# A change to a kernel

A Trainium2 kernel in raw Bass. Each change is traced through the code before it is run; then its result is given, and at the end why.

## The inputs

From the reference program:

~~~python
kernel_name = 'mk_early_fusion_embed_d2_tok_img256_r4_675be0'
~~~

The reference program's inputs, by name, type and shape:

~~~text
x: float32 [4, 64, 64, 64]
x_txt: int32 [4, 32]
L0_tok_conv1_w: float32 [16, 64]
L0_tok_conv1_b: float32 [16]
L0_tok_bn_gamma: float32 [16]
L0_tok_bn_beta: float32 [16]
L0_tok_bn_mean: float32 [16]
L0_tok_bn_var: float32 [16]
L0_tok_conv2_w: float32 [9, 16]
L0_tok_conv2_b: float32 [9]
L0_txt_A_w: float32 [8000, 64]
L0_txt_C_w: float32 [8000, 64]
L0_txt_U_w: float32 [8000, 64]
L0_txt_ln_g: float32 [64]
L0_txt_ln_b: float32 [64]
L0_txt_W: float32 [64, 64]
L0_txt_b: float32 [64]
L0_attn_gamma: float32 [64]
L0_attn_beta: float32 [64]
L0_attn_Wq: float32 [64, 256]
L0_attn_Wk: float32 [64, 256]
L0_attn_Wv: float32 [64, 256]
L0_attn_Wg: float32 [64, 256]
L0_attn_bg: float32 [256]
L0_attn_Wo: float32 [256, 64]
L0_attn_bo: float32 [64]
L0_ffn_router_w: float32 [8, 64]
L0_ffn_w1: float32 [8, 64, 64]
L0_ffn_b1: float32 [8, 64]
L0_ffn_w2: float32 [8, 64, 64]
L0_ffn_b2: float32 [8, 64]
L1_attn_W_Q: float32 [64, 64]
L1_attn_W_K: float32 [64, 64]
L1_attn_W_V: float32 [64, 64]
L1_ffn_Wg: float32 [64, 8]
L1_ffn_bg: float32 [8]
L1_ffn_bias: float32 [8]
L1_ffn_W1: float32 [8, 64, 128]
L1_ffn_b1: float32 [8, 128]
L1_ffn_W2: float32 [8, 128, 64]
L1_ffn_b2: float32 [8, 64]
~~~

## The kernel

This version passes the check below. Parts that the changes do not touch are left out, as marked.

~~~python
from contextlib import ExitStack
import numpy as np
import concourse.bass as bass
from concourse import mybir
F32 = mybir.dt.float32
F32R = mybir.dt.float32r
I32 = mybir.dt.int32
U32 = mybir.dt.uint32
ALU = mybir.AluOpType
ACT = mybir.ActivationFunctionType
X = mybir.AxisListType.X
P = 128
B, C, HH, WW = 4, 64, 64, 64
D = 64
TXT = 32
L = C * HH + TXT
NT = (L + P - 1) // P
TG = 3
NG = NT // TG
# ... lines 20 to 24 left out
E = 8
GAMMA = 0.96875
# ... lines 27 to 34 left out
def steps(eng, step):
    step(0, 0, 1, 2)
    with eng.Fori(0, (NG - 3) // 2) as i:
        for u in (0, 1):
            step(2 * i + 1 + u, 1 - u, 2 * i + 2 + u, 2 * i + 3 + u)
    step(NG - 2, 1, NG - 1, None)
    step(NG - 1, 0, None, None)
def late(g, n):
    return not isinstance(g, int) or g >= n
def build(nc, a, out, wd_dram):
    with ExitStack() as ctx:
        top = ctx
        def sb(name, shape, dt=F32, where=None):
            return (where or ctx).enter_context(nc.sbuf_tensor(name, shape, dt))
        def sem(name):
            return ctx.enter_context(nc.semaphore(name))
        hid = sb("hid", [P, B, NT, D])
# ... lines 52 to 66 left out
        lnbuf = sb("lnbuf", [P, 3, 2, GW])
        cen, sq, zz = lnbuf[:, 0], lnbuf[:, 1], lnbuf[:, 2]
        sems = {}
        def S(name):
            if name not in sems:
                sems[name] = sem(name)
            return sems[name]
        const_ready = S("const_ready")
        def grp(g):
            return hid[:, :, bass.ds(g * TG, TG) if not isinstance(g, int) else slice(g * TG, g * TG + TG), :]
        def four(x):
            return x.rearrange("p (b t d) -> p b t d", b=B, t=TG)
        def three(x):
            return x.rearrange("p (b t) -> p b t", b=B)
        def bc(x, n):
            return x.unsqueeze(3).to_broadcast([P, B, TG, n])
        embed = ExitStack()
        XW = WW + 2
        with embed:
            rows = sb("rows", [P, 2, 3, CP, XW], F32, embed)
            xch = sb("xch", [P, HH * WW], F32, embed)
            xch2 = lnbuf[:, :, :, :].rearrange("p a b n -> p (a b n)")[:, 0:HH * WW]
            yact = sb("yact", [P, 2, 512], F32, embed)
            wdT = sb("wdT", [P, 2, 512], F32, embed)
            wdyn = sb("wdyn", [P, 2, KK, WW], F32, embed)
            ring = sb("ring", [P, RING, CP, WW], F32, embed)
            pair_b = sb("pair_b", [P, CP, WW], F32, embed)
            w1c = sb("w1c", [P, 2 * CK], F32, embed)
            w2c = sb("w2c", [P, 32], F32, embed)
            w2b = sb("w2b", [P, 1], F32, embed)
            bnv = sb("bnv", [P, 10], F32, embed)
            tx = {n: sb("tx_" + n, s, F32, embed) for n, s in dict(
                a=[P, D], c=[P, D], u=[P, D], uT=[D, P], aT=[D, P], s=[P, TXT], p=[P, TXT], m=[P, 8],
                g=[P, D], b=[P, D], wT=[D, D], ob=[P, D], z=[P, D], zT=[D, P], o=[P, D], q=[P, D]).items()}
            ids = sb("tx_ids", [P, 1], I32, embed)
            idc = sb("tx_idc", [P, 2], U32, embed)
        wrB = sb("wrB", [P, 2, 2 * E], F32)
        fw1 = sb("fw1", [P, E * D], F32)
        fb1 = sb("fb1", [P, 4], F32)
        fw2 = sb("fw2", [P, 4, D], F32)
        gw1 = sb("gw1", [P, E * P], F32)
        gw1x = sb("gw1x", [P, E * P], F32)
        b1row = sb("b1row", [P, E * P], F32)
        gw2 = sb("gw2", [P, E, D], F32)
        bias2 = sb("bias2", [P, 2, 2, P], F32)
        bias2H = sb("bias2H", [P, 2, 2, P], F32R)
        bias2S = sb("bias2S", [P, 2, 2, P], F32R)
        pickH = sb("pickH", [P, 2, 2, E], F32)
        pick = sb("pick", [P, 2, E], F32)
        pickM = sb("pickM", [P, 2 * E * D], F32R)
        NQ = 5 * D
        wqk = sb("wqk", [P, NQ], F32)
        wqkH = sb("wqkH", [P, NQ], F32R)
        wqkL = sb("wqkL", [P, NQ], F32R)
# ... lines 121 to 134 stand in the diff
            prodX = sb("prodX", [P, 8, 256], F32, attn)
            part = sb("part", [P, 64], F32, attn)
# ... lines 137 to 144 stand in the diff
            return zs1[:, slot, TG * P * mc + t0:TG * P * mc + t0 + n]
        deep = ExitStack()
        with deep:
            zst = sb("zst", [P, 2, GT, 2, D], F32R, deep)
            zt = sb("zt", [P, 2, GT * P], F32R, deep)
            lg = sb("lg", [P, 12, GT * E], F32, deep)
            rt = sb("rt", [P, 8, GT], F32, deep)
            comb = sb("comb", [P, GT * E], F32, deep)
            pickZ = sb("pickZ", [P, 2 * E * P], F32R, deep)
            zc = sb("zc", [P, 4, TW], F32, deep)
            ztm = sb("ztm", [P, 2, 2, TW], F32, deep)
            tabc = sb("tabc", [P, 2, 2 * TG, 2 * D], F32, deep)
            combS = sb("combS", [P, GT, 32], F32R, deep)
            combT = sb("combT", [P, 2, TW], F32R, deep)
            experts = ExitStack()
            with experts:
                hact = sb("hact", [P, 4, 2, TW], F32, experts)
                hc = sb("hc", [P, 4, 2, TW], F32, experts)
                obuf = sb("obuf", [P, 2, TW], F32, experts)
            retain = ExitStack()
            with retain:
                rA = sb("rA", [P, 2, B, D], F32, retain)
                rB = sb("rB", [P, 2, B, D], F32, retain)
                rot = sb("rot", [P, TG, 2, B, D], F32, retain)
                val = sb("val", [P, TG, B, D], F32, retain)
                qkT = sb("qkT", [P, TG, 4, P], F32, retain)
                pmat = sb("pmat", [P, TG, B, P], F32, retain)
                state = sb("state", [P, TG, B, D], F32, retain)
                stt = sb("stt", [P, 2, D], F32, retain)
        ps = ctx.enter_context(nc.psum_tensor("ps", [P, 8, 512], F32))
        block = ctx.enter_context(nc.Block())
        A = a
        def gram_pe(pe):
            pe.wait_ge(S("txt_put"), 16 * B)
            def back(g, par):
# ... lines 180 to 186 stand in the diff
                mm.then_inc(S("z1_turned"), 1)
                for t in range(TG):
                    rows_ = TXT if isinstance(g, int) and g == NG - 1 and t == TG - 1 else P
                    for m in range(2):
                        first = isinstance(g, int) and g == 0 and t == 0
                        last = isinstance(g, int) and g == NG - 1 and t == TG - 1
                        mm = pe.matmul(ps[:, m, 0:256], z[0:rows_, t, 2 * m:2 * m + 2, :].rearrange("p b d -> p (b d)"), z[0:rows_, t, :, :],
                                       start=first, stop=last, skip_group_check=True)
# ... lines 195 to 200 stand in the diff
                    h = 64 * (t % 2)
                    mm = pe.matmul(ps[:, 4 + 2 * m + t % 2, 256 * (t // 2):256 * (t // 2) + 256], gramS[h:h + 64, t // 2, P * m:P * m + P],
                                   wk2[h:h + 64, :], start=True, stop=True, skip_group_check=True)
            mm.then_inc(S("x_ready"), 1)
            pe.wait_ge(S("part_ready"), 1)
            for s in range(B):
                h = 64 * (s % 2)
                mm = pe.matmul(ps[:, 2 + s % 2, 32 * (s // 2):32 * (s // 2) + 32], ones[h:h + 64, :], part[h:h + 64, 32 * (s // 2):32 * (s // 2) + 32],
                               start=True, stop=True, skip_group_check=True)
            mm.then_inc(S("att_ready"), 1)
            pe.wait_ge(S("gw1_in"), 16 * 2)
            for q in range(2):
                mm = pe.matmul(ps[:, 6 + q, :], ones[:, :], gw1[:, 512 * q:512 * q + 512], start=True, stop=True)
            mm.then_inc(S("w1sum_mm"), 1)
            pe.wait_ge(S("wmix_ready"), 1)
            def mix(g, par):
                for s in range(B):
                    for mc in range(2):
                        k = 2 * s + mc
                        if late(g, 1) or k >= 2:
# ... lines 221 to 233 stand in the diff
            def project(k, slot, bank):
                pe.wait_ge(S("og_ready"), 2 * k + 2)
                if not isinstance(k, int) or k >= 2:
                    pe.wait_ge(S("att_added"), k - 1)
                for t in range(TG):
                    for mc in range(2):
                        mm = pe.matmul(ps[:, 4 + bank, D * t:D * t + D], gated(slot, mc, P * t, P), wo[:, mc, :],
                                       start=(mc == 0), stop=(mc == 1), skip_group_check=True)
                mm.then_inc(S("proj_ready"), 1)
            mix(0, 0)
            with pe.Fori(1, NG) as g:
                mix(g, 0)
            project(4 * NG - 1, 1, 1)
        def ln_stats(v, ph, g, par):
            for _ in ln_stats_parts(v, ph, g, par):
                pass
        def ln_stats_parts(v, ph, g, par):
            link = chain(v, ph + "ln_v", g, 3)
            link(v.tensor_reduce(three(ln_sum[:, par]), grp(g), X, ALU.add))
            yield
            link(v.tensor_scalar(ln_mean[:, par], ln_sum[:, par], 1.0 / D, None, ALU.mult))
            v.tensor_tensor(four(cen[:, par]), grp(g), bc(three(ln_mean[:, par]), D), ALU.subtract).then_inc(S(ph + "cen_ready"), 1)
        def ln_var_v(v, ph, g, par, k1, k0):
            v.wait_ge(S(ph + "sq_ready"), g + 1)
            link = chain(v, ph + "ln_v", g, 3, start=2)
            link(v.tensor_reduce(three(ln_var[:, par]), four(sq[:, par]), X, ALU.add))
            v.tensor_scalar(ln_ve[:, par], ln_var[:, par], k1, k0, ALU.mult, ALU.add).then_inc(S(ph + "ve_ready"), 1)
        def ln_norm(v, ph, g, par):
            v.wait_ge(S(ph + "rs_ready"), g + 1)
            v.tensor_tensor(four(zz[:, par]), four(cen[:, par]), bc(three(ln_rs[:, par]), D), ALU.mult).then_inc(S(ph + "z_ready"), 1)
        def next_norms_v(v, ph):
            for g in (0, 1):
                ln_stats(v, ph, g, g)
                yield
                ln_var_v(v, ph, g, g, 1.0 / D, EPS)
                yield
            ln_norm(v, ph, 0, 0)
            yield
            ln_norm(v, ph, 1, 1)
            yield
        def first_norms_v(v, ph):
            moe_sum_v(v, ph, 0, 0)
            yield
            moe_sum_v(v, ph, 1, 1)
            yield
            yield
            yield
            moe_var_v(v, ph, 0, 0)
            yield
            yield
            moe_var_v(v, ph, 1, 1)
            yield
        def split_low(v, ph, g, par):
            v.wait_ge(S(ph + "zh_ready"), g + 1)
            v.tensor_tensor(zst[:, par, :, 1, :], zz[:, par].rearrange("p (j d) -> p j d", d=D), zst[:, par, :, 0, :].bitcast(F32),
                            ALU.subtract).then_inc(S(ph + "zl_ready"), 1)
        def chain(eng, name, g, per, start=0):
            k = [start]
            def link(ins):
                k[0] += 1
                ins.then_inc(S(name), 1)
                eng.wait_ge(S(name), g * per + k[0])
# ... lines 296 to 302 left out
        def moe_sum_v(v, ph, g, par):
            link = chain(v, ph + "sum_v", g, 1)
            link(v.tensor_reduce(three(ln_sum[:, par]), grp(g), X, ALU.add))
            v.tensor_scalar(ln_mean[:, par], ln_sum[:, par], 1.0 / D, None, ALU.mult).then_inc(S(ph + "mean_ready"), 1)
        def moe_var_v(v, ph, g, par):
# ... lines 308 to 310 left out
            v.tensor_scalar(ln_ve[:, par], ln_var[:, par], 1.0 / D, EPS, ALU.mult, ALU.add).then_inc(S(ph + "ve_ready"), 1)
        def moe_center_p(p, ph, g, par):
            p.wait_ge(S(ph + "mean_ready"), g + 1)
            p.tensor_tensor(four(cen[:, par]), grp(g), bc(three(ln_mean[:, par]), D), ALU.subtract).then_inc(S(ph + "cen_ready"), 1)
        def moe_norm_p(p, ph, g, par):
# ... lines 316 to 320 left out
            p.tensor_tensor(zk, cen[:, par].rearrange("p (h k d) -> p h k d", h=2, d=D),
                            ln_rs[:, par].rearrange("p (h k) -> p h k", h=2).unsqueeze(3).to_broadcast([P, 2, 2 * TG, D]), ALU.mult).then_inc(S(ph + "z_ready"), 1)
# ... lines 323 to 327 left out
        half = (slice(0, 64), slice(64, P))
# ... lines 329 to 363 left out
        def mix1_pe(pe):
# ... lines 365 to 420 left out
            for u in range(U - LAG, U):
                outputs(NG - 1, 0, u)
            pe.wait_ge(S("mh_added"), 2 * NG - 2)
            turn_back(pe, "m", NG - 1, 0)
            pe.wait_ge(S("mh_added"), 2 * NG - 1)
            turn_back(pe, "m", NG - 1, 1)
        def mix2_pe(pe):
# ... lines 428 to 494 left out
            pe.wait_ge(S("ret_added"), NT)
# ... lines 496 to 498 left out
            for u in range(U - 2, U):
                outputs(NG - 1, 0, u)
            pe.wait_ge(S("xh_added"), 2 * NG - 1)
            turn_back(pe, "x", NG - 1, 1)
        def ret_pe(pe):
# ... lines 504 to 511 left out
            def project(g, par, t):
# ... lines 513 to 517 left out
                for b in range(B):
                    zb = zt[:, par, P * (TG * b + t):P * (TG * b + t) + P]
                    for dst, c in ((ps[:, b // 2, 256 * (b % 2):256 * (b % 2) + 256], slice(0, 4 * D)), (ps[:, 2, D * b:D * b + D], slice(4 * D, NQ))):
                        for n, w in enumerate((wqkH, wqkL)):
                            mm = pe.matmul(dst, zb, w[:, c], start=(n == 0), stop=(n == 1), skip_group_check=True)
                mm.then_inc(S("qkv_mm"), 1)
            def turn_qk(g, t):
# ... lines 525 to 528 left out
                for pair in range(2):
                    for n in range(2):
                        mm = pe.transpose(ps[:, 4, P * (2 * pair + n):P * (2 * pair + n) + P], rot[:, t, n, 2 * pair:2 * pair + 2, :].rearrange("p b d -> p (b d)"), ident[:, :])
                mm.then_inc(S("qkT_mm"), 1)
            def scores(g, t):
                k = TG * g + t
                pe.wait_ge(S("qkT_ready"), k + 1)
                if late(g, 1) or t >= 1:
                    pe.wait_ge(S("pmat_ready"), k)
                for b in (0, 2, 1, 3):
                    h = slice(64 * (b % 2), 64 * (b % 2) + 64)
                    mm = pe.matmul(ps[:, 5 + b % 2, P * (b // 2):P * (b // 2) + P], qkT[h, t, 2 * (b // 2) + 1, :], qkT[h, t, 2 * (b // 2), :], start=True, stop=True,
                                   skip_group_check=True)
                mm.then_inc(S("score_mm"), 1)
            def outputs(k, t):
                pe.wait_ge(S("state_ready"), k + 1)
                pe.wait_ge(S("pmat_ready"), k + 1)
                for b in range(B):
                    pe.matmul(ps[:, 3, D * b:D * b + D], qkT[:, t, 2 * (b // 2), :], state[:, t, b, :], start=True, stop=False,
                              skip_group_check=True)
                    mm = pe.matmul(ps[:, 3, D * b:D * b + D], pmat[:, t, b, :], val[:, t, b, :], start=False, stop=True,
                                   skip_group_check=True)
                mm.then_inc(S("ret_mm"), 1)
            def key_values(g, t):
                k = TG * g + t
                pe.wait_ge(S("val_ready"), k + 1)
                for pair in range(2):
                    mm = pe.matmul(ps[:, 3, 256 + P * pair:256 + P * pair + P], rot[:, t, 1, 2 * pair:2 * pair + 2, :].rearrange("p b d -> p (b d)"), val[:, t, 2 * pair:2 * pair + 2, :],
                                   start=True, stop=True, skip_group_check=True)
                mm.then_inc(S("kv_mm"), 1)
            def step(g, par, ahead, far):
                for t in range(TG):
                    up = t == 1 and ahead is not None
                    if up:
                        turn(ahead, 1 - par, 0)
                    scores(g, t)
                    if up:
                        turn(ahead, 1 - par, 1)
                    if late(g, 1) or t >= 1:
                        outputs(TG * g + t - 1, (t - 1) % TG)
                    if up:
                        turn(ahead, 1 - par, 2)
                    key_values(g, t)
                    if t < TG - 1 or ahead is not None:
                        turn_qk(g if t < TG - 1 else ahead, (t + 1) % TG)
                    if t == 0:
                        project(g, par, 2)
                    elif ahead is not None:
                        project(ahead, 1 - par, t - 1)
            pe.wait_ge(S("state_zero"), 1)
            for q in range(SETS):
                turn(0, 0, q)
            project(0, 0, 0)
            turn_qk(0, 0)
            project(0, 0, 1)
# ... lines 584 to 595 stand in the diff
                if ahead is not None:
                    if late(g, 1):
                        v.wait_ge(S("z1_ready"), g)
                    ln_norm(v, "a", ahead, 1 - par)
                if far is not None:
# ... lines 601 to 607 stand in the diff
            ln_norm(v, "a", 0, 0)
            var(1, 1)
            steps(v, step)
            v.wait_ge(S("gram_mm"), NG)
# ... lines 612 to 619 stand in the diff
                                     wq2[:, :].unsqueeze(1).unsqueeze(1).to_broadcast([P, 2, 2, 256]), ALU.mult))
            v.tensor_reduce(part[:, :], prodX[:, :, :].rearrange("p m (h c) -> p (m h) c", c=HC), X, ALU.add).then_inc(S("part_ready"), 1)
            v.wait_ge(S("att_ready"), 1)
            SC = 1.0 / np.sqrt(HC) / np.sqrt(L)
            a4 = at[:, :].rearrange("p (s t h) -> p s t h", s=B, t=B)
            b4 = at2[:, :].rearrange("p (s t h) -> p s t h", s=B, t=B)
            m3 = atm[:, :].rearrange("p (s h) -> p s h", s=B)
            link(v.tensor_scalar(at[:, :].rearrange("p (q r x) -> p r q x", q=2, r=2), ps[:, 2:4, 0:64].rearrange("p r (q x) -> p r q x", q=2), float(SC), None, ALU.mult))
            link(v.tensor_reduce(m3, a4.rearrange("p s t h -> p s h t"), X, ALU.max))
            v.tensor_tensor(a4, a4, m3.unsqueeze(2).to_broadcast([P, B, B, HEADS]), ALU.subtract).then_inc(S("att_sub"), 1)
            v.wait_ge(S("att_exp"), 1)
            link(v.tensor_reduce(m3, b4.rearrange("p s t h -> p s h t"), X, ALU.add))
            link(v.reciprocal(atm[:, :], atm[:, :]))
            link(v.tensor_tensor(b4, b4, m3.unsqueeze(2).to_broadcast([P, B, B, HEADS]), ALU.mult))
            for s in range(B):
                for pair in range(2):
                    for h in range(2):
# ... lines 637 to 645 stand in the diff
                    for mc in range(2):
                        k = 2 * s + mc
                        v.wait_ge(S("sig_ready"), 8 * g + k + 1)
                        if (late(g, 1) or s >= 2) and mc == 0:
                            v.wait_ge(S("proj_ready"), 4 * g + s - 1)
                        v.tensor_tensor(gated(s % 2, mc, 0, TG * P), sig[:, mc, :], ps[:, mc, 0:TG * P], ALU.mult).then_inc(S("og_ready"), 1)
                        if between:
                            next(between, None)
                    if late(g, 1) or s >= 1:
                        add(g if s else g - 1, (s - 1) % B, 4 * g + s - 1)
            def add(g, s, k):
                v.wait_ge(S("proj_ready"), k + 1)
                dst = hid[:, s, bass.ds(g * TG, TG) if not isinstance(g, int) else slice(g * TG, g * TG + TG), :]
                v.tensor_tensor(dst, dst, ps[:, 4 + s % 2, 0:TG * D].rearrange("p (t d) -> p t d", d=D), ALU.add).then_inc(S("att_added"), 1)
            gate(0)
            with v.Fori(1, NG - 1) as g:
                gate(g)
            v.wait_ge(S("att_added"), 4 * 2)
            gate(NG - 1, first_norms_v(v, "m"))
            add(NG - 1, B - 1, 4 * NG - 1)
            v.wait_ge(S("att_added"), 4 * NG)
            v.sem_inc(S("attn_free"), 1)
        def deep_prep_p(p, link):
            p.memset(bias2[:, :, :, :], 0.0).then_inc(S("zeroed"), 1)
            p.memset(wrB[:, :, :], 0.0).then_inc(S("zeroed"), 1)
            for e in range(E):
                p.memset(desc[:, e:e + 1], float(E - e))
            spots = ident[:, :].rearrange("p (h c y) -> p h c y", h=2, c=2)
            for h in range(2):
                ins = p.tensor_tensor(pickH[:, h], spots[:, h, :, 0:E], spots[:, h, :, E:2 * E], ALU.add)
            link(ins)
            link(p.tensor_tensor(pick[:, :, :], pickH[:, 0], pickH[:, 1], ALU.add))
            p.tensor_copy(pickM[:, :].rearrange("p (x n) -> p x n", n=D), pick[:, :, :].rearrange("p q e -> p (q e)").unsqueeze(2).to_broadcast([P, 2 * E, D]))
            p.tensor_tensor(lgb[:, 0:E], lgb[:, 0:E], lgb2[:, :], ALU.add)
            p.wait_ge(S("deepw_in"), 16 * (8 + 3 + 2 + 32))
            p.wait_ge(S("w1sum_out"), 1)
            p.wait_ge(S("gw1_in"), 16 * 2)
            p.tensor_tensor(gw1x[:, :], gw1x[:, :], gw1[:, :], ALU.add).then_inc(S("w1_p"), 1)
            p.tensor_scalar(b1row[:, :], b1row[:, :], 1.0 / D, 0.0, ALU.mult, ALU.add).then_inc(S("w1_p"), 1)
            p.wait_ge(S("w1_p"), 2)
            p.tensor_tensor(gw1x[:, :], gw1x[:, :], b1row[:, :], ALU.add)
            link(p.tensor_copy(wqkH[:, :], wqk[:, :]))
            p.tensor_tensor(wqkL[:, :], wqk[:, :], wqkH[:, :].bitcast(F32), ALU.subtract)
            link(p.tensor_copy(bias2H[:, :, :, :], bias2[:, :, :, :]))
            link(p.tensor_tensor(bias2S[:, :, :, :], bias2[:, :, :, :], bias2H[:, :, :, :].bitcast(F32), ALU.subtract))
            for r in range(0, P, 32):
                ins = p.tensor_copy(bias2S[r:r + 16, :, :, :], bias2H[r:r + 16, :, :, :])
            link(ins)
            p.sem_inc(S("deep_ready"), 1)
        R = lambda n: lg[:, n, :].rearrange("p (j e) -> p j e", e=E)
        bce = lambda x: x.unsqueeze(2).to_broadcast([P, GT, E])
        row = lambda x: x.unsqueeze(1).to_broadcast([P, GT, E])
        def top_two(v, ph, g):
            link = chain(v, ph + "top_v", g, 11)
            v.wait_ge(S(ph + "lg_ready"), g + 1)
            src = ps[:, 7, 0:GT * E].rearrange("p (j e) -> p j e", e=E)
            if ph == "x":
                ins = v.tensor_tensor(R(0), src, row(lgb[:, 0:E]), ALU.add)
            else:
                ins = v.tensor_copy(R(0), src)
            ins.then_inc(S(ph + "lg_used"), 1)
            v.wait_ge(S(ph + "lg_used"), g + 1)
            cur = 0
            for n in range(2):
# ... lines 710 to 713 left out
                link(v.tensor_tensor(R(1), R(1), row(desc[:, :]), ALU.mult))
# ... lines 715 to 719 left out
                if n == 0:
                    link(v.scalar_tensor_tensor(lg[:, 4, :], lg[:, 2, :], -1e30, lg[:, 0, :], ALU.mult, ALU.add))
                    cur = 4
                    yield
            v.tensor_tensor(rt[:, 3, :], rt[:, 0, :], rt[:, 1, :], ALU.subtract).then_inc(S(ph + "gap_ready"), 1)
            yield
        def weights(v, ph, g):
            link = chain(v, ph + "wgt_v", g, 4)
            v.wait_ge(S(ph + "tanh_ready"), g + 1)
            v.tensor_scalar(rt[:, 6, :], rt[:, 4, :], -0.5, 0.5, ALU.mult, ALU.add)
            link(v.tensor_scalar(rt[:, 5, :], rt[:, 4, :], 0.5, 0.5, ALU.mult, ALU.add))
            v.tensor_tensor(R(2), R(2), bce(rt[:, 5, :]), ALU.mult)
            link(v.tensor_tensor(R(3), R(3), bce(rt[:, 6, :]), ALU.mult))
# ... lines 733 to 735 left out
            cs = combS[:, :, :].rearrange("p j (r x e) -> p j r x e", r=2, x=2)
            if late(g, 1):
                v.wait_ge(S(ph + "ct_mm"), g)
            link(v.tensor_scalar(cs[:, :, :, 0, :], cj, 1.0, None, ALU.mult))
            v.tensor_tensor(cs[:, :, :, 1, :], cj, cs[:, :, :, 0, :].bitcast(F32), ALU.subtract).then_inc(S(ph + "comb_ready"), 1)
# ... lines 741 to 747 left out
        def mix1_v(v):
            U = 8
            def weigh(g, u):
# ... lines 751 to 754 left out
                v.tensor_tensor(hc[:, u % 4], hact[:, u % 4], ps[:, 4:6, 0:TW], ALU.mult).then_inc(S("mhc_ready"), 1)
            def step(g, par, ahead, far):
                top = top_two(v, "m", ahead) if ahead is not None else None
                wgt = weights(v, "m", ahead) if ahead is not None else None
                for u in range(U):
# ... lines 760 to 773 left out
                    if u == 0 and ahead is None:
                        v.wait_ge(S("mh_added"), 4)
                        v.wait_ge(S("mhz_added"), NG)
                        v.wait_ge(S("mtp_ready"), 2 * NG)
# ... lines 778 to 787 left out
            add_chunk(v, "m", NG - 1, 0)
            add_chunk(v, "m", NG - 1, 1)
        def mix2_v(v):
            U = 16
            def scale(g, par, u):
# ... lines 793 to 795 left out
                v.scalar_tensor_tensor(zc[:, u % 4, :], ztm[:, par, u // 8, :], 1.0, ps[:, 4 + u % 2, 0:TW], ALU.add, ALU.mult).then_inc(S("xzc_ready"), 1)
# ... lines 797 to 819 left out
            v.wait_ge(S("ret_added"), NT)
# ... lines 821 to 828 left out
            add_chunk(v, "x", NG - 1, 1)
        def ret_v(v):
            def rope(g, par, t):
# ... lines 832 to 839 left out
                v.tensor_tensor(rA[:, :, :, :].rearrange("p n b d -> p b n d"), q4(0), tb(0), ALU.mult)
                v.tensor_tensor(rB[:, :, :, :].rearrange("p n b d -> p b n d"), q4(2 * D), tb(1), ALU.mult).then_inc(S("rope_read"), 1)
            def mask(g, t):
                k = TG * g + t
                v.wait_ge(S("score_mm"), k + 1)
                v.tensor_tensor(pmat[:, t, :, :].rearrange("p (j r) n -> p r j n", r=2), ps[:, 5:7, 0:256].rearrange("p r (j n) -> p r j n", j=2), causal[:, :].unsqueeze(1).unsqueeze(1).to_broadcast([P, 2, 2, P]),
                                ALU.mult).then_inc(S("pmat_ready"), 1)
            def add(k):
                dst = hid[:, :, bass.ds(k, 1) if not isinstance(k, int) else slice(k, k + 1), :].rearrange("p b t d -> p b (t d)")
                v.tensor_tensor(dst, dst, ps[:, 3, 0:256].rearrange("p (b d) -> p b d", b=B), ALU.add).then_inc(S("ret_added"), 1)
            def update(g, t):
                k = TG * g + t
                v.wait_ge(S("kv_mm"), k + 1)
                if late(g, 1) or t >= 1:
                    add(k - 1)
                for h in range(2):
                    r = slice(64 * h, 64 * h + 64)
                    own = state[r, t, :, :].rearrange("p (j r) d -> p r j d", r=2)[:, h]
                    kv = ps[r, 3, 256:512].rearrange("p (j c) -> p j c", j=2)[:, :, D * h:D * h + D]
                    ins = v.tensor_tensor(stt[r, :, :], own, kv, ALU.add)
                ins.then_inc(S("stt_v"), 1)
                v.wait_ge(S("stt_v"), k + 1)
                for h in range(2):
                    r = slice(64 * h, 64 * h + 64)
                    new = state[r, (t + 1) % TG, :, :].rearrange("p (j r) d -> p r j d", r=2)[:, h]
                    ins = v.tensor_scalar(new, stt[r, :, :], float(GAMMA ** P), None, ALU.mult)
                ins.then_inc(S("state_ready"), 1)
            def var(g, par):
                ln_var_v(v, "r", g, par, 1.0 / D, EPS)
            def step(g, par, ahead, far):
                for t in range(TG):
                    if t < TG - 1 or ahead is not None:
                        rope(g if t < TG - 1 else ahead, par if t < TG - 1 else 1 - par, (t + 1) % TG)
                    if t == 0 and late(g, 1) and ahead is not None:
                        ln_norm(v, "r", ahead, 1 - par)
                    mask(g, t)
                    if t == 0 and late(g, 1) and ahead is not None:
                        split_low(v, "r", ahead, 1 - par)
                    if ahead is None and t == 0:
                        v.wait_ge(S("ret_added"), 2 * TG)
                        moe_sum_v(v, "x", 0, 0)
                        moe_sum_v(v, "x", 1, 1)
                    if ahead is None and t:
                        moe_var_v(v, "x", t - 1, t - 1)
                    if t == 1 and far is not None:
                        ln_stats(v, "r", far, par)
                    if t == 2 and far is not None:
                        var(far, par)
                    update(g, t)
            v.wait_ge(S("mh_added"), 2 * NG)
            v.memset(state[:, :, :, :], 0.0).then_inc(S("state_zero"), 1)
            rope(0, 0, 0)
            steps(v, step)
            v.wait_ge(S("ret_mm"), NT)
            add(NT - 1)
        def attn_s(s):
# ... lines 896 to 902 stand in the diff
                high(g, par)
            ln_scalar(s, "a", 0, 0)
            ln_scalar(s, "a", 1, 1)
            steps(s, step)
            s.wait_ge(S("att_sub"), 1)
            s.activation(at2[:, :], at[:, :], ACT.Exp).then_inc(S("att_exp"), 1)
            s.wait_ge(S("w1sum_mm"), 1)
            s.activation(gw1x[:, :].rearrange("p (q n) -> p q n", q=2), ps[:, 6:8, :], ACT.Copy, scale=-1.0 / P).then_inc(S("w1sum_out"), 1)
            def gate(g, last=False):
                for k in range(8):
                    s.wait_ge(S("mix_ready"), 8 * g + k + 1)
                    if late(g, 1) or k >= 2:
                        s.wait_ge(S("og_ready"), 8 * g + k - 1)
                    s.activation(sig[:, k % 2, :], ps[:, 2 + k % 2, 0:TG * P], ACT.Sigmoid, bias=bgc[:, k % 2:k % 2 + 1]).then_inc(S("sig_ready"), 1)
                    if last and k in (2, 4):
                        ln_scalar(s, "m", k // 2 - 1, k // 2 - 1)
            gate(0)
            with s.Fori(1, NG - 1) as g:
                gate(g)
            gate(NG - 1, last=True)
        def split_s(s, ph, g, par):
            s.wait_ge(S(ph + "z_ready"), g + 1)
            if late(g, 2):
                s.wait_ge(S(ph + "tp_ready"), SETS * (g - 1))
            s.activation(zst[:, par, :, 0, :], zz[:, par].rearrange("p (j d) -> p j d", d=D), ACT.Copy).then_inc(S(ph + "zh_ready"), 1)
        def evac_s(s, ph, g, par, banks):
            for q in range(SETS):
                s.wait_ge(S(ph + "tp_ready"), SETS * g + q + 1)
                s.activation(zt[:, par, 512 * q:512 * q + 512], ps[:, banks[q % len(banks)], :], ACT.Copy).then_inc(S(ph + "zt_ready"), 1)
        def tanh_s(s, ph, g):
            s.wait_ge(S(ph + "gap_ready"), g + 1)
            s.activation(rt[:, 4, :], rt[:, 3, :], ACT.Tanh, scale=0.5).then_inc(S(ph + "tanh_ready"), 1)
        def evac_z(s, ph, g, par, c):
            s.wait_ge(S(ph + "tp_ready"), 2 * g + c + 1)
            s.activation(ztm[:, par, c, :], ps[:, 7, 0:TW], ACT.Copy).then_inc(S(ph + "zt_ready"), 1)
        def evac_comb(s, ph, g, par):
            s.wait_ge(S(ph + "ct_mm"), g + 1)
            s.activation(combT[:, par, :], ps[:, 7, 0:TW], ACT.Copy).then_inc(S(ph + "ct_ready"), 1)
        def evac_out(s, ph, U, g, c):
            s.wait_ge(S(ph + "y_mm"), U * g + U // 2 * (c + 1))
            if late(g, 1):
                s.wait_ge(S(ph + "y_back"), 2 * g + c - 1)
            s.activation(obuf[:, c, :], ps[:, 6, 0:TW], ACT.Copy).then_inc(S(ph + "ob_ready"), 1)
        def first_s(s, ph):
            for c in range(2):
                evac_z(s, ph, 0, 0, c)
            tanh_s(s, ph, 0)
            evac_comb(s, ph, 0, 0)
        def mix1_s(s):
            U = 8
            s.wait_ge(S("deep_ready"), 1)
            s.wait_ge(S("attn_free"), 1)
            def act(g, u):
                s.wait_ge(S("mh_mm"), U * g + u + 1)
# ... lines 957 to 983 left out
            evac_out(s, "m", U, NG - 1, 1)
        def mix2_s(s):
# ... lines 986 to 1012 left out
            evac_out(s, "x", U, NG - 1, 1)
        def ret_s(s):
            def values(g, t):
                s.wait_ge(S("qkv_mm"), TG * g + t + 1)
                s.activation(val[:, t, :, :], ps[:, 2, 0:4 * D].rearrange("p (b d) -> p b d", b=B), ACT.Copy).then_inc(S("val_ready"), 1)
            def turned(g, t):
                s.wait_ge(S("qkT_mm"), TG * g + t + 1)
                s.activation(qkT[:, t, :, :], ps[:, 4, :].rearrange("p (n q) -> p n q", n=4), ACT.Copy).then_inc(S("qkT_ready"), 1)
# ... lines 1021 to 1041 left out
        def attn_p(p):
            p.wait_ge(S("embed_done"), 1)
            p.memset(wgp[:, :, :], 0.0).then_inc(S("zeroed"), 1)
            p.wait_ge(S("row_in"), 16 * 5)
            row = lambda x: x[:, :].unsqueeze(1).unsqueeze(1).to_broadcast([P, B, TG, D])
            def affine(g, par):
# ... lines 1048 to 1052 left out
                link(p.tensor_tensor(z3, four(zz[:, par]), row(gam), ALU.mult))
# ... lines 1054 to 1063 left out
            p.wait_ge(S("acen_ready"), NG)
            for b in range(B):
                ins = p.tensor_tensor(hid[:, b], hid[:, b], bo_row[:, :].unsqueeze(1).to_broadcast([P, NT, D]), ALU.add)
            ins.then_inc(S("bo_added"), 1)
# ... lines 1068 to 1081 left out
        def ret_p(p):
# ... lines 1083 to 1085 left out
            def step(g, par, ahead, far):
                for t in range(TG):
# ... lines 1088 to 1091 left out
                    if ahead is None and t == 1:
                        p.wait_ge(S("rzl_ready"), NG)
# ... lines 1094 to 1096 left out
            for h in range(2):
                ins = p.tensor_copy(z4[:, h], pickH[:, h].rearrange("p q e -> p (q e)").unsqueeze(2).to_broadcast([P, 2 * E, D]))
            ins.then_inc(S("pickz_ready"), 1)
# ... lines 1100 to 1104 left out
        def _(sp):
# ... lines 1106 to 1109 left out
            def xch_load(pair):
                for u in range(2):
                    sp.dma_start((xch, xch2)[pair][64 * u:64 * u + 64, :], A["x"][2 * pair + u].rearrange("c h w -> c (h w)")).then_inc(S("xch_in"), 16)
# ... lines 1113 to 1137 left out
            for b in range(B):
                sp.dma_start(hid[0:TXT, b, NT - 1, :], tx["o"][TXT * b:TXT * b + TXT, :]).then_inc(S("txt_put"), 16)
# ... lines 1140 to 1145 left out
            for h in range(2):
                sp.dma_start(wgp[64 * h:64 * h + 64, h, :], A["L0_attn_Wg"]).then_inc(S("attw_in"), 16)
# ... lines 1148 to 1150 left out
            for h in range(2):
                r = slice(64 * h, 64 * h + 64)
# ... lines 1153 to 1158 left out
            for h in range(2):
                sp.dma_start(fw2[64 * h:64 * h + 64, :, :], A["L0_ffn_w2"][bass.ds(h, E // 2, step=2)].rearrange("e f d -> f e d")).then_inc(n, 16)
            sp.wait_ge(S("zeroed"), 3)
            for h in range(2):
                r = slice(64 * h, 64 * h + 64)
                sp.dma_start(wrB[r, 0, E * h:E * h + E], A["router_wT"]).then_inc(n, 16)
                sp.dma_start(wrB[r, 1, E * h:E * h + E], A["L1_ffn_Wg"]).then_inc(n, 16)
            for lay, src in enumerate(("L0_ffn_b2", "L1_ffn_b2")):
# ... lines 1167 to 1171 left out
            def tab_load(g, par):
                if late(g, 2):
                    sp.wait_ge(S("rope_read"), TG * (g - 1))
                sp.dma_start(tabc[:, par], A["tables"][g if isinstance(g, int) else bass.ds(g, 1)] if isinstance(g, int)
                             else A["tables"][bass.ds(g, 1)].rearrange("o p t c -> (o p) t c")).then_inc(S("tab_in%d" % par), 16)
# ... lines 1177 to 1179 left out
            with sp.Fori(0, (NG - 3) // 2) as i:
                for u in (0, 1):
                    tab_load(2 * i + 2 + u, u)
            tab_load(NG - 1, 0)
            for g0, g1 in ((0, 4), (4, 8), (8, NG)):
                sp.wait_ge(S("xh_added"), 2 * g1)
                t0, t1 = TG * g0, min(TG * g1, NT - 1)
                for b in range(B):
                    sp.dma_start(out[b, t0 * P:t1 * P, :].rearrange("(t p) d -> p t d", p=P), hid[:, b, t0:t1, :]).then_inc(S("out_done"), 16)
            for b in range(B):
                sp.dma_start(out[b, (NT - 1) * P:L, :], hid[0:TXT, b, NT - 1, :]).then_inc(S("out_done"), 16)
            sp.wait_ge(S("out_done"), 16 * 4 * B)
        @block.tensor
        def _(pe):
# ... lines 1194 to 1196 left out
            def conv(pair):
                pe.wait_ge(S("xch_in"), 32 * (pair + 1))
                for r in range(2):
                    k = 2 * pair + r
                    if pair:
                        pe.wait_ge(S("y_ready"), k - 1)
                    for j in range(4):
                        n = 4 * r + j
                        mm = pe.matmul(ps[32 * j:32 * j + 32, CONV + r, :], w1c[:, :], (xch, xch2)[pair][:, 512 * n:512 * n + 512], start=True, stop=True,
                                       skip_group_check=True)
                    mm.then_inc(S("conv_ready"), 1)
                for r in range(2):
                    k = 2 * pair + r
# ... lines 1210 to 1212 left out
                    for j in range(4):
                        q = slice(32 * j, 32 * j + 32)
# ... lines 1215 to 1233 left out
            for r in range(3):
# ... lines 1235 to 1242 left out
                for b in range(B):
                    s = slice(TXT * b, TXT * b + TXT)
# ... lines 1245 to 1259 left out
        def _(v):
# ... lines 1261 to 1263 left out
            link(v.memset(hid[:, :, NT - 1, :], 0.0))
# ... lines 1265 to 1269 left out
            link(v.tensor_tensor(bnv[:, 7:8], bnv[:, 6:7], bnv[:, 1:2], ALU.mult))
            link(v.tensor_tensor(bnv[:, 8:9], bnv[:, 0:1], bnv[:, 3:4], ALU.subtract))
            link(v.tensor_tensor(bnv[:, 8:9], bnv[:, 8:9], bnv[:, 7:8], ALU.mult))
# ... lines 1273 to 1282 left out
            for r in range(3):
# ... lines 1284 to 1288 left out
                v.tensor_scalar(tx["s"][:, :], sc, tx["m"][:, 0:1], None, ALU.subtract).then_inc(S("tx_v"), 1)
                v.wait_ge(S("tx_e"), r + 1)
                link(v.reciprocal(tx["m"][:, 2:3], tx["m"][:, 1:2]))
                v.tensor_scalar(tx["p"][:, :], tx["s"][:, :], tx["m"][:, 2:3], None, ALU.mult).then_inc(S("tx_v"), 1)
# ... lines 1293 to 1298 left out
            link(v.tensor_scalar(tx["m"][:, 3:4], tx["m"][:, 3:4], 1.0 / D, None, ALU.mult))
            link(v.tensor_scalar(tx["u"][:, :], tx["u"][:, :], tx["m"][:, 3:4], None, ALU.subtract))
            link(v.tensor_tensor(tx["q"][:, :], tx["u"][:, :], tx["u"][:, :], ALU.mult))
            link(v.tensor_reduce(tx["m"][:, 4:5], tx["q"][:, :], X, ALU.add))
            v.tensor_scalar(tx["m"][:, 4:5], tx["m"][:, 4:5], 1.0 / D, EPS, ALU.mult, ALU.add).then_inc(S("tx_v"), 1)
            v.wait_ge(S("root_ready"), 2)
            link(v.tensor_scalar(tx["z"][:, :], tx["u"][:, :], tx["m"][:, 5:6], None, ALU.mult))
            link(v.tensor_tensor(tx["z"][:, :], tx["z"][:, :], tx["g"][:, :], ALU.mult))
# ... lines 1307 to 1311 left out
            def tap(buf, u, i, j):
                return v.tensor_tensor(buf, rows[:, u, i, :, j:j + WW], wdyn[:, u, 3 * i + j, :].unsqueeze(1).to_broadcast([P, CP, WW]), ALU.mult)
            for b in range(B):
# ... lines 1315 to 1317 left out
                for n, taps in enumerate(TERMS):
# ... lines 1319 to 1336 left out
        def _(s):
            s.wait_ge(S("v_set"), 2)
            s.wait_ge(S("bn_ready"), 1)
            def conv(pair):
                for r in range(2):
                    k = 2 * pair + r
                    s.wait_ge(S("conv_ready"), k + 1)
                    if pair:
                        s.wait_ge(S("wd_mm"), k - 1)
                    s.activation(yact[:, r, :], ps[:, 4 + r, :], ACT.Relu, bias=bnv[:, 8:9], scale=bnv[:, 7:8]).then_inc(S("y_ready"), 1)
                for r in range(2):
                    k = 2 * pair + r
                    s.wait_ge(S("wd_mm"), k + 1)
                    if pair:
# ... lines 1351 to 1353 left out
                    for j in range(4):
                        h0 = 8 * (4 * r + j)
                        s.dma_start(wd_dram[pair, :, h0:h0 + 8, :].rearrange("k h w -> k (h w)"), wdT[32 * j:32 * j + 2 * KK, r, :]).then_inc(S("wd_stored"), 16)
            def store(b):
                s.wait_ge(S("term_used"), NTERM * (b + 1))
                s.activation(hid[:, b, 0:NT - 1, :], ps[:, 4 * (b % 2):4 * (b % 2) + 4, :].rearrange("p a (c w) -> p (a c) w", w=WW), ACT.Copy).then_inc(S("embed_out"), 1)
# ... lines 1360 to 1372 left out
        def _(p):
# ... lines 1374 to 1385 left out
            for n, k in (("a", "A"), ("c", "C")):
                p.indirect_dma_start(out=tx[n][:, :], out_offset=None, in_=A["L0_txt_%s_w" % k],
                                     in_offset=bass.IndirectOffsetOnAxis(ap=idc[:, 0:1], axis=0)).then_inc(S("gath_in"), 16)
# ... lines 1389 to 1396 left out
def rotary_tables():
# ... lines 1398 to 1400 left out
    pos = np.arange(NT * P, dtype=f)
# ... lines 1402 to 1405 left out
    local = (np.arange(NT * P) % P)[:, None]
    dq, dk = GAMMA ** local, GAMMA ** (-local.astype(np.float64))
    out = np.zeros((NT * P, 2, 2 * D), f)
    for n, (w, m) in enumerate(((scale, dq), (1.0 / scale, dk))):
# ... lines 1410 to 1412 left out
    t = out.reshape(NG, TG, P, 2, 2 * D).transpose(0, 2, 1, 3, 4)
    return np.ascontiguousarray(t.reshape(NG, P, 2 * TG, 2 * D))
# ... lines 1415 to 1458 left out
~~~

## The check

Each version is built for the chip and then run in the instruction-level simulator with its race detector on. The run must end, and the outputs must be finite and agree with the reference within bounds. A version can fail by a data race, a semaphore race, a deadlock, NaN or inf, wrong values, a read of memory that it has not written, or a refusal by the build. The simulator fills memory that was never written with NaN and refuses most reads of bytes that still belong to an earlier tile. The race detector takes semaphore waits and drains, with what follows from them, as order. Queue order serves between TensorE's matmuls and transposes, except in the row-tile case below; on another engine it does not order a compute instruction's write after an earlier compute instruction's read, whatever the distance. It also counts as data races, when nothing orders them, two engines on one PSUM bank and 32-partition quadrant, reads included; two matmuls from different row tiles of one tiling mode into one bank and quadrant; and two Pool instructions in which different Q7 cores both read or both write the same 16 partitions, the cores being counted from each operand's start partition. A wait on an engine's compute instruction covers its earlier compute instructions. Most reads of SBUF or PSUM bytes last written under another tensor's name are refused, padding included.

## Change 1, to the kernel above

~~~diff
--- before.py
+++ after.py
@@ -121,14 +121,11 @@
         attn = ExitStack()
         with attn:
             zs1 = sb("zs1", [P, 2, GW], F32, attn)
-            ztH = sb("ztH", [P, 2, NT * P], F32R, attn)
-            ztL = sb("ztL", [P, 2, NT * P], F32R, attn)
+            ztA = sb("ztA", [P, 2, NT * P], F32, attn)
             wk2 = sb("wk2", [P, 256], F32, attn)
             wq2 = sb("wq2", [P, 256], F32, attn)
             wv2 = sb("wv2", [P, 256], F32, attn)
             wgp = sb("wgp", [P, 2, 256], F32, attn)
-            wgH = sb("wgH", [P, 2, 256], F32R, attn)
-            wgL = sb("wgL", [P, 2, 256], F32R, attn)
             wo = sb("wo", [P, 2, D], F32, attn)
             bgc = sb("bgc", [P, 2], F32, attn)
             gramS = sb("gramS", [P, 2, 256], F32, attn)
@@ -137,8 +134,6 @@
             at = sb("at", [P, P], F32, attn)
             at2 = sb("at2", [P, P], F32, attn)
             atm = sb("atm", [P, 4 * HEADS], F32, attn)
-            wmH = sb("wmH", [P, B, 2, 256], F32R, attn)
-            wmL = sb("wmL", [P, B, 2, 256], F32R, attn)
             sig = sb("sig", [P, 2, TG * P], F32, attn)
         wmix = prodX[:, :, :].rearrange("p (s r) c -> p s r c", s=B)
         def gated(slot, mc, t0, n):
@@ -180,7 +175,7 @@
                 z = zs1[:, par].rearrange("p (t b d) -> p t b d", b=B, t=TG)
                 pe.wait_ge(S("z1_ready"), g + 1)
                 if late(g, 2):
-                    pe.wait_ge(S("zt_split"), g - 1)
+                    pe.wait_ge(S("z1h_ready"), g - 1)
                 for pair in range(2):
                     for t in range(TG):
                         mm = pe.transpose(ps[:, 2 + 2 * par + pair, P * t:P * t + P], z[:, t, 2 * pair:2 * pair + 2, :].rearrange("p b d -> p (b d)"), ident[:, :])
@@ -195,6 +190,7 @@
                 mm.then_inc(S("gram_mm"), 1)
             steps(pe, lambda g, par, ahead, far: back(g, par))
             pe.wait_ge(S("gram_out"), 1)
+            pe.wait_ge(S("z1h_ready"), NG)
             pe.wait_ge(S("attw_in"), 16 * 10)
             for m in range(2):
                 for t in range(B):
@@ -221,13 +217,9 @@
                             pe.wait_ge(S("og_ready"), 8 * g + k - 1)
                         cs = slice(P * mc, P * mc + P)
                         tok = bass.ds(g * TG * P, TG * P) if not isinstance(g, int) else slice(g * TG * P, (g + 1) * TG * P)
-                        n = 0
                         for pair in range(2):
-                            for w, z in ((wmH, ztH), (wmH, ztL), (wmL, ztH)):
-                                pe.matmul(ps[:, mc, 0:TG * P], w[:, s, pair, cs], z[:, pair, tok], start=(n == 0), stop=(n == 5))
-                                n += 1
-                        for n, (w, z) in enumerate(((wgH, ztH), (wgH, ztL), (wgL, ztH))):
-                            mm = pe.matmul(ps[:, 2 + mc, 0:TG * P], w[:, s % 2, cs], z[:, s // 2, tok], start=(n == 0), stop=(n == 2))
+                            pe.matmul(ps[:, mc, 0:TG * P], wmix[:, s, pair, cs], ztA[:, pair, tok], start=(pair == 0), stop=(pair == 1))
+                        mm = pe.matmul(ps[:, 2 + mc, 0:TG * P], wgp[:, s % 2, cs], ztA[:, s // 2, tok], start=True, stop=True)
                         mm.then_inc(S("mix_ready"), 1)
                     if late(g, 1) or s >= 1:
                         project(4 * g + s - 1, (s - 1) % 2, (s - 1) % 2)
@@ -584,12 +576,6 @@
             steps(pe, step)
             outputs(TG * NG - 1, TG - 1)
         def attn_v(v, once):
-            def low(g, par):
-                v.wait_ge(S("z1h_ready"), g + 1)
-                tok = bass.ds(g * TG * P, TG * P) if not isinstance(g, int) else slice(g * TG * P, (g + 1) * TG * P)
-                for pair in range(2):
-                    ins = v.tensor_tensor(ztL[:, pair, tok], ps[:, 2 + 2 * par + pair, 0:TG * P], ztH[:, pair, tok].bitcast(F32), ALU.subtract)
-                ins.then_inc(S("zt_split"), 1)
             def var(g, par):
                 ln_var_v(v, "a", g, par, (1.0 + EPS) / D, EPS * EPS)
             def step(g, par, ahead, far):
@@ -601,7 +587,6 @@
                     ln_stats(v, "a", far, par)
                 if far is not None:
                     var(far, par)
-                low(g, par)
             ln_stats(v, "a", 0, 0)
             var(0, 0)
             ln_stats(v, "a", 1, 1)
@@ -612,8 +597,6 @@
             v.tensor_copy(gramS[:, :, :], ps[:, 0:2, 0:256]).then_inc(S("gram_out"), 1)
             v.wait_ge(S("attw_in"), 16 * 10)
             link = once
-            link(v.tensor_scalar(wgH[:, :, :], wgp[:, :, :], 1.0, None, ALU.mult))
-            link(v.tensor_tensor(wgL[:, :, :], wgp[:, :, :], wgH[:, :, :].bitcast(F32), ALU.subtract))
             v.wait_ge(S("x_ready"), 1)
             for h in range(2):
                 link(v.tensor_tensor(prodX[:, 4 * h:4 * h + 4, :].rearrange("p (s r) c -> p r s c", r=2), ps[:, 4 + 2 * h:6 + 2 * h, :].rearrange("p r (s c) -> p r s c", s=2),
@@ -637,9 +620,7 @@
                         r = slice(64 * h, 64 * h + 64)
                         ins = v.tensor_tensor(wmix[r, s, pair, :].rearrange("p (h c) -> p h c", c=HC), wv2[r, :].rearrange("p (h c) -> p h c", c=HC),
                                               b4[r, s, 2 * pair + h, :].unsqueeze(2).to_broadcast([64, HEADS, HC]), ALU.mult)
-            link(ins)
-            link(v.tensor_scalar(wmH[:, :, :, :], wmix[:, :, :, :], 1.0, None, ALU.mult))
-            v.tensor_tensor(wmL[:, :, :, :], wmix[:, :, :, :], wmH[:, :, :, :].bitcast(F32), ALU.subtract).then_inc(S("wmix_ready"), 1)
+            ins.then_inc(S("wmix_ready"), 1)
             v.wait_ge(S("bo_added"), 1)
             def gate(g, between=()):
                 for s in range(B):
@@ -896,7 +877,7 @@
             def high(g, par):
                 tok = bass.ds(g * TG * P, TG * P) if not isinstance(g, int) else slice(g * TG * P, (g + 1) * TG * P)
                 s.wait_ge(S("z1_turned"), g + 1)
-                s.activation(ztH[:, :, tok], ps[:, 2 + 2 * par:4 + 2 * par, 0:TG * P], ACT.Copy).then_inc(S("z1h_ready"), 1)
+                s.activation(ztA[:, :, tok], ps[:, 2 + 2 * par:4 + 2 * par, 0:TG * P], ACT.Copy).then_inc(S("z1h_ready"), 1)
             def step(g, par, ahead, far):
                 if far is not None:
                     ln_scalar(s, "a", far, par)
~~~

### Trace

1. The hunks in order.
   - Allocations: `ztH`/`ztL` (F32R) become one `ztA` (F32, `[P, 2, NT*P]`); `wgH`, `wgL`, `wmH` and `wmL` go.
   - `gram_pe.back`: the wait on `zt_split` becomes one on `z1h_ready`, for banks 2 to 5.
   - After the gram: PE gains `wait_ge(S("z1h_ready"), NG)`.
   - `mix`: six plus three split matmuls become two plus one fp32 matmuls on `wmix`, `wgp` and `ztA`.
   - `attn_v`: `low` and its call are removed, with `zt_split`.
   - The `wgH`/`wgL` operations go.
   - The `wmH`/`wmL` operations go; `wmix_ready` moves to the last `wmix` write.
   - `attn_s.high`: the destination becomes `ztA`.

2. Space and overlap. L = 4096 + 32, so NT = 33 and NG = 11. `attn` loses 33792 bytes (`ztL`), 4096 (`wgH`, `wgL`) and 16384 (`wmH`, `wmL`) per partition, so space shrinks. `attn` and `deep` are entered one after the other, so they share a base address, and `wk2` onward moves down over other `deep` tensors. Could an early `deep` write hit a live `attn` tensor? With GW = 768 (B·TG·D), `zs1` takes 0 to 6144 and `ztA` 6144 to 39936, exactly where `zs1` and `ztH` stood. Bytes 39936 to 73728 held `ztL`, which `mix` read up to group 10; they now hold `wk2` to `sig`, and those that live long (`wgp`, `wo`, `bgc`, `wmix`, `sig`) end at about the same time. `v.wait_ge(S("att_added"), 4 * NG)` before `attn_free` covers the last project, hence PE's earlier mixes, and through `og_ready` the `sig` uses. That release covers the moved tensors as well. The SP lines that guard the first loads into `wk2` and its neighbours against `embed` are left out.

3. PSUM banks in the gram loop. Group g transposes into banks 2+2par and 3+2par; the only reader is now `high` on ScalarE, which increments `z1h_ready`. At g = 0 there is no wait, at g = 1 only one for 0, and the banks differ (2,3 then 4,5). At g = 2, PE waits `z1h_ready >= 1`, so group 0 is evacuated from banks 2 and 3. At g = 5 it waits for 4, covering groups 0 to 3, and group 3 used banks 4 and 5. At g = 10 it waits for 9, covering group 8. `high` itself waits `z1_turned >= g + 1`. PE and ScalarE never meet on a bank.

4. Leaving the loop. The x matmuls write banks 4 to 7, and group 9 left banks 4 and 5 to ScalarE. `gram_out` comes from VectorE, which no longer waits on ScalarE's copies, so it orders nothing there. The added `pe.wait_ge(S("z1h_ready"), NG)` requires all 11 copies before those matmuls. It also covers banks 2 and 3 of group 10 before the `att_ready` matmuls, and makes every `ztA` column visible to `mix`. ScalarE needs only `z1_turned`, which PE has already issued, so the new wait closes no cycle.

5. Does anything still wait on `zt_split`? The printed waits on it are gone with the diff. The `attn_p` lines 1048 to 1052 and 1054 to 1063 are left out and are not judged.

6. Waits lost with `low`: VectorE no longer waits `z1h_ready >= g + 1` per step, nor has it the operation after that. The Vector buffers must then be ordered otherwise.
   - `cen[par]`: `ln_norm(g)` in step g-1 reads it, and `ln_stats(g+2)` in step g writes it. Between them, the `link` of the reduces in `ln_stats(g+1)` and `ln_stats(g+2)` waits on a later VectorE increment, which covers the read. ScalarE's read of `cen` precedes `sq_ready`, which `ln_var_v` waits for.
   - `ln_mean`: its reader increments `cen_ready`; the squares follow that and VectorE waits for `sq_ready`.
   - `ln_var`: its reader increments `ve_ready`, and `rs_ready` in `ln_norm` follows it. Pool's read of `ln_ve` also ends before `rs_ready`.
   - `sq[par]` and `ln_rs[par]`: ScalarE and Pool write the next ones only after `cen_ready` or `ve_ready` of group g+2, which VectorE raises after its reads of group g.
   - `zz[1-par]`: `v.wait_ge(S("z1_ready"), g)` remains before `ln_norm(ahead)`, covering Pool's read of group g-1.
   None of these relied on `low`.

7. `gated` later overwrites `zs1`. Its earlier readers on PE are the transposes and gram matmuls, and VectorE has waited `gram_mm >= NG`, which covers earlier PE instructions. This holds without `low`.

8. `wmix` as a direct operand. It is a view of `prodX`, `(s r) c` with s = 4, r = 2. The loop writes 4 × 2 × 2 pieces, both partition halves of all eight rows, so all 256 columns are written under the name `prodX`. The increment rides on the last piece (s=3, pair=1, h=1); a wait on it covers the fifteen earlier writes. The overwrite of `prodX` follows `part`'s reduce: `part_ready`, then PE, then `att_ready`, which VectorE waits for. `link(ins)` also held VectorE back, but the next operations touch `sig`, `ps`, `zs1` and `hid`, not `wmix` or `at2`.

9. `wgp` as a direct operand. `attn_p` clears it and two DMAs fill the diagonal halves; PE itself has `pe.wait_ge(S("attw_in"), 16 * 10)` before `mix`, and that is the full count by the matching VectorE wait. So no dependence remains on the removed `wgH` operations. The zero half makes `ztA[:, s // 2]` select image `s % 2`, as before. The order of the clear before those DMAs lies in left-out lines, which served the old VectorE read too.

10. Operand legality. Both matmul operands are fp32: stationary `[128, 128]`, moving `[128, 384]`. The output is 384 fp32, 1536 bytes of one 2 KiB bank. `high` writes F32 to SBUF through ScalarE, which is allowed. `project` already multiplies fp32 SBUF tensors inside the same `Fori`. The moving slice stays `bass.ds(g * TG * P, TG * P)` in the free dimension.

11. Accumulation: `start=(pair == 0), stop=(pair == 1)` in bank mc and a single start/stop in bank 2+mc. One group is open per bank, so the Trainium skill's rule that a first matmul clears its whole bank harms nothing here. `mix_ready` sits on the gate matmul, issued after both value matmuls; PE matmuls complete in order. The `og_ready >= 8g + k - 1` wait is untouched, so k = 2 of group 0 needs 1 and k = 0 of group 1 needs 7.

12. Values: the split sum H·H + H·L + L·H approximated the fp32 product, and the new form computes it from unsplit operands. Padding tokens of tile 32 come from cleared `hid`, so `ztA` is finite in all 33 tiles, and groups 0 to 10 fill all 4224 columns of both pairs.

13. Weighing. No fault is met on the printed lines. The riskiest new access is PE reusing banks 4 and 5, and reading `ztA`, with VectorE no longer in between; `pe.wait_ge(S("z1h_ready"), NG)` closes it. The remaining doubt is the shifted `attn` addresses against left-out loads. The forecast is a pass.

Verdict before the run: it passes the check (chance of passing: 87 in 100).

### Result

The version passed the check. It also gave the right result on a Trainium2 chip.

## Why change 1 passed

A near version failed with a data race:

~~~text
PsumBankConflict: PSUM bank conflict (core 0): PE WRITE(ps) and the earlier Activation READ(ps) both use PSUM bank 4, partitions 0-31, and nothing orders them: the earlier instruction is Activation instruction #52 and engine PE is only synchronized with Activation instructions through #51.
Prior Instruction I-5472 : ACT Activation wait:S[z1_turned]>=10 out=[dt.float32@ztA_set+3456:[[8448, 128], [4224, 2], [1, 384]]] in=[dt.float32@ps_set+2048:[[4096, 128], [512, 2], [1, 384]], 0, 1, 0] func=ActivationFunctionType.Copy  update:S[z1h_ready]++1
[cut]
~~~

From that version to this one:

~~~diff
--- before.py
+++ after.py
@@ -191,4 +191,5 @@
             steps(pe, lambda g, par, ahead, far: back(g, par))
             pe.wait_ge(S("gram_out"), 1)
+            pe.wait_ge(S("z1h_ready"), NG)
             pe.wait_ge(S("attw_in"), 16 * 10)
             for m in range(2):
~~~

The most fragile place is the exit from the gram loop. The x matmuls write `ps[:, 4 + 2 * m + t % 2, ...]`, starting with bank 4, and group 9 (`step(NG - 2, 1, NG - 1, None)`, par 1) was transposed into banks 4 and 5, which `high` reads on ScalarE.

In the loop PE's last wait is `z1h_ready >= g - 1` at g = 10, that is 9, covering copies 0 to 8. In the kernel before the change `gram_out` covered the rest: VectorE ran `low`, which waited `z1h_ready >= g + 1`, up to 11. With `low` gone, `gram_out` no longer covers ScalarE's copies 9 and 10. The added `pe.wait_ge(S("z1h_ready"), NG)` supplies all 11.

The near version lacks only that line. Its message names the ScalarE copy waiting `z1_turned` >= 10, with `ztA` offset 3456 = 9 × 384 and `ps` offset 2048 = bank 4: group 9, Activation #52, while PE is ordered only through #51. The PE write is likely the first x matmul (m = 0, t = 0).

The deciding rule is in the check and the message, and the Trainium skill's PSUM page agrees: two engines on one bank and quadrant, with nothing ordering them, conflict. No chip result is shown for the near version; by that page such an overlap can end in status 1004 and wrong data.

The trace in hindsight. The forecast was right. Step 4 decided it: it found group 9 in banks 4 and 5, saw that `gram_out` no longer ordered ScalarE's copies, and closed it with the added wait; the near version's message confirms this. Steps 3, 11 and 12 recount correctly (4 covers groups 0 to 3; 1 and 7; 11 × 384 = 4224), as do step 2's 39936 and 73728.



Steps 2, 5, 6 and 9 rested partly on left-out lines: the early SP loads, Pool's waits and its `z1_ready` increment, `ln_scalar` and `ln_pool`, and the full count of `attw_in`. The pass settles for the simulator the doubts about shifted addresses, `zt_split` and the `wgp` loads; the right result on the chip is one run's evidence.

To carry over. When a change removes a consumer that waited on another engine's PSUM reads, list what its later increments carried, and check that the next writer of those banks, after the loop as well as inside it, waits for the last reads, directly or through another engine.
